# A change to a kernel

A Trainium2 kernel in raw Bass. Each change is traced through the code before it is run; then its result is given, and at the end why.

## The inputs

From the reference program:

~~~python
kernel_name = 'mk_adj_resnorm_d2_adj_256_c4acf1'
~~~

The reference program's inputs, by name, type and shape:

~~~text
x: float32 [128, 128, 256]
adj: float32 [128, 128, 128]
L0_gnn_w_se: float32 [3, 256]
L0_gnn_b_se: float32 [3]
L0_gnn_conv1_w: float32 [256, 256, 1]
L0_gnn_bn1_g: float32 [256]
L0_gnn_bn1_b: float32 [256]
L0_gnn_bn1_m: float32 [256]
L0_gnn_bn1_v: float32 [256]
L0_gnn_conv2_w: float32 [256, 256, 17]
L0_gnn_bn2_g: float32 [256]
L0_gnn_bn2_b: float32 [256]
L0_gnn_bn2_m: float32 [256]
L0_gnn_bn2_v: float32 [256]
L0_gnn_w_msg: float32 [256, 256]
L0_gnn_b_msg: float32 [256]
L0_gnn_w_ih: float32 [768, 512]
L0_gnn_b_ih: float32 [768]
L0_gnn_w_hh: float32 [768, 256]
L0_gnn_b_hh: float32 [768]
L1_gnn_weight: float32 [256, 256]
L1_gnn_bias: float32 [256]
~~~

## The kernel

This version passes the check below. Parts that the changes do not touch are left out, as marked.

~~~python
from contextlib import ExitStack
import concourse.bass as bass
from concourse import mybir
F32 = mybir.dt.float32
F32R = mybir.dt.float32r
ALU = mybir.AluOpType
ACT = mybir.ActivationFunctionType
P = 128
KT = 2
D = KT * P
GB = 4
COLS = GB * P
# ... lines 13 to 28 left out
def wait(engine, semaphore, count):
    if not isinstance(count, int) or count > 0:
        engine.wait_ge(semaphore, count)
def rounded_parts(engine, chain, high, low, value):
    sem, n = chain
    engine.tensor_copy(high, value).then_inc(sem, 1)
    engine.wait_ge(sem, n + 1)
    engine.tensor_tensor(low, value, high.bitcast(F32), ALU.subtract).then_inc(sem, 1)
    return sem, n + 2
def transform_weights_and_rows(nc, taps, tap_dft, xT, conv1_wT, bn1, identity, row_dft, weights_f, spectra):
    with ExitStack() as ctx:
        def sb(name, shape, dt=F32):
            return ctx.enter_context(nc.sbuf_tensor("tr_" + name, shape, dt))
        def sem(name):
            return ctx.enter_context(nc.semaphore("tr_" + name))
        def bank(name):
            return ctx.enter_context(nc.psum_tensor("tr_" + name, [P, COLS], F32))
# ... lines 46 to 56 left out
        tp = [sb(f"taps_parts_{i}", [STACK, COLS], F32R) for i in range(2)]
# ... lines 58 to 67 left out
        w_raw, dft_raw, ident, all_ones, diag, tdft_raw = views
# ... lines 69 to 102 left out
        def _(sp):
            for dst, src in ((w_raw, conv1_wT), (bn[:, 0:4], bn1), (dft_raw, row_dft), (ident, identity),
# ... lines 105 to 134 left out
        def _(pool):
# ... lines 136 to 140 left out
            for n, (to, of, other, op) in enumerate(((3, 3, 4, ALU.add), (3, 3, 5, ALU.pow), (0, 0, 3, ALU.mult),
                                                     (2, 2, 0, ALU.mult), (1, 1, 2, ALU.subtract))):
# ... lines 143 to 147 left out
            def step(q, j, t):
                pool.wait_ge(s_xh, q + 1)
                pool.tensor_tensor(xp[j % 2][1][:], x[j % 2][:], xp[j % 2][0][:].bitcast(F32), ALU.subtract).then_inc(s_xl, 1)
            pairs(pool, step)
        @block.scalar
        def _(act):
            def x_high(q, j, t):
# ... lines 155 to 157 left out
                act.activation(xp[j % 2][0][:], x[j % 2][:], ACT.Copy).then_inc(s_xh, 1)
            def taps_high(q, j, t):
                act.wait_ge(s_t[j % 2], 48 * (2 * t + j // 2 + 1))
                for half in range(2):
                    if later(q, 1):
                        act.wait_ge(s_tm, 2 * (q - 1) + half + 1)
                    act.activation(tp[half][:], raw[j % 2][:, half * COLS:(half + 1) * COLS], ACT.Copy).then_inc(s_th, 1)
# ... lines 165 to 167 left out
            def step(q, j, t):
# ... lines 169 to 176 left out
                for half in range(2):
                    act.wait_ge(s_tm, 2 * q + half + 1)
                    act.activation(spectrum[j % 2][:, half * COLS:(half + 1) * COLS], t_banks[half][0:ROWS, :], ACT.Copy).then_inc(s_te, 1)
# ... lines 180 to 183 left out
        def _(dve):
            dve.wait_ge(s_pool, 3)
            dve.wait_ge(s_bn, 5)
            for n in range(2):
                for k in range(KT):
                    at_ = n * D + k * P
                    dve.tensor_scalar(diag[:, at_:at_ + P], ident, bn[:, n, k:k + 1], None, ALU.mult).then_inc(s_diag, 1)
# ... lines 191 to 197 left out
            for k in range(KT):
                dve.tensor_tensor(w_raw[:, k], w_raw[:, k], b_bank[:, 0:D], ALU.mult).then_inc(s_w, 1)
            dve.tensor_copy(bias[:], b_bank[0:64, D:2 * D]).then_inc(s_w, 1)
            dve.wait_ge(s_w, 9)
            dve.tensor_tensor(bias[32:64, :], b_bank[32:64, D:2 * D], bias[32:64, :].bitcast(F32), ALU.subtract).then_inc(s_w, 1)
            chain = rounded_parts(dve, (s_w, 10), w[0][:], w[1][:], w_raw)
            assert chain[1] == SETUP
            def taps_low(q, j, half):
                dve.wait_ge(s_th, 2 * q + half + 1)
                cols = slice(half * COLS, (half + 1) * COLS)
                dve.tensor_tensor(tp[half][64:STACK, :], raw[j % 2][64:STACK, cols],
                                  tp[half][64:STACK, :].bitcast(F32), ALU.subtract).then_inc(s_tl, 1)
            def spectrum_of(q, j, k):
                dve.wait_ge(s_f, KT * q + k + 1)
                dve.tensor_scalar(spectra[:, k, :, :, bass.ts(q, 2)].rearrange("p r w b -> p b w r"),
                                  f_banks[k][:, 0:2 * WINDOWS * ROWS].rearrange("p (b w r) -> p b w r", b=2, w=WINDOWS),
                                  1.0, None, ALU.mult).then_inc(s_e, 1)
            def step(q, j, t):
                dve.wait_ge(s_hh, q + 1)
                dve.scalar_tensor_tensor(hp[j % 2][1][:].rearrange("p b d -> p (b d)"), c_banks[j % 2][:], 0.0,
                                         hp[j % 2][0][:].rearrange("p b d -> p (b d)").bitcast(F32),
                                         ALU.max, ALU.subtract).then_inc(s_hl, 1)
# ... lines 220 to 231 left out
        def _(pe):
            pe.wait_ge(s_diag, 4)
            for n in range(4):
                mm = nc.tensor.matmul(b_bank[:, n * P:(n + 1) * P], all_ones, diag[:, n * P:(n + 1) * P], start=True, stop=True)
            mm.then_inc(s_bc, 1)
            def conv1(q, j):
# ... lines 238 to 241 left out
                for b in range(2):
# ... lines 243 to 248 left out
                    mm = nc.tensor.matmul(to, ones[:], bias[:], start=False, stop=True)
                mm.then_inc(s_c, 1)
            def dft_of(q, j):
# ... lines 252 to 254 left out
                for k in range(KT):
                    if later(q, 1):
                        pe.wait_ge(s_e, KT * (q - 1) + k + 1)
                    for b in range(2):
                        for n, (l, r) in enumerate(((0, 0), (0, 1), (1, 0))):
                            mm = nc.tensor.matmul(f_banks[k][:, b * size:(b + 1) * size],
                                                  hp[i][l][:, b, k * P:(k + 1) * P], dft[r][:], start=n == 0, stop=n == 2)
                    mm.then_inc(s_f, 1)
# ... lines 263 to 276 left out
def multiply_spectra(nc, spectra, weights_f, products_f):
    with ExitStack() as ctx:
        def sb(name, shape, dt=F32):
            return ctx.enter_context(nc.sbuf_tensor("ms_" + name, shape, dt))
        def sem(name):
            return ctx.enter_context(nc.semaphore("ms_" + name))
# ... lines 283 to 326 left out
        def _(pool):
            def step(f, i, t):
                pool.wait_ge(s_wh, f + 1)
                pool.tensor_tensor(w[i][1][:], w_raw[i][:], w[i][0][:].bitcast(F32), ALU.subtract).then_inc(s_wl, 1)
            frequencies(pool, step)
        @block.scalar
        def _(act):
            def high(f, i, t):
# ... lines 335 to 337 left out
                act.activation(w[i][0][:], w_raw[i][:], ACT.Copy).then_inc(s_wh, 1)
            high(0, 0, 0)
            def step(f, i, t):
                if not (isinstance(f, int) and f + 1 >= FREQS):
                    high(f + 1, 1 - i, t + i)
                for v in range(WINDOWS):
                    act.wait_ge(s_mm, WINDOWS * f + v + 1)
                    wait(act, s_y, 2 * (WINDOWS * f + v))
                    act.activation(b_copy[:], b_banks[v][:], ACT.Copy).then_inc(s_b, 1)
            frequencies(act, step)
        @block.vector
        def _(dve):
            def split(f, v, i):
# ... lines 351 to 354 left out
                dve.tensor_scalar(h[v][0][:], source, 1.0, None, ALU.mult).then_inc(s_hh, 1)
                dve.wait_ge(s_hh, n + 1)
                dve.tensor_tensor(h[v][1][:], source, h[v][0][:].bitcast(F32), ALU.subtract).then_inc(s_hl, 1)
            for v in range(WINDOWS):
                split(0, v, 0)
            def step(f, i, t):
                for v in range(WINDOWS):
# ... lines 362 to 370 left out
                    else:
                        dve.tensor_tensor(y[v][:, 0, :], a_banks[v][:, 0, :], b_copy[:, 1, :], ALU.subtract).then_inc(s_y, 1)
# ... lines 373 to 375 left out
        def _(pe):
            def step(f, i, t):
                pe.wait_ge(s_wl, f + 1)
                for v in range(WINDOWS):
# ... lines 380 to 382 left out
                    for r, bank in ((0, a_banks[v]), (1, b_banks[v])):
                        n = 0
                        for a, b in ((0, 0), (0, 1), (1, 0)):
                            for k in range(KT):
                                mm = nc.tensor.matmul(bank[:], h[v][a][:, k, r, :], w[i][b][:, k], start=n == 0, stop=n == 5)
                                n += 1
                    mm.then_inc(s_mm, 1)
            frequencies(pe, step)
def gated_layer_and_graph_layer(nc, xT, adjT, products_f, inverse_dft, bn2, w_seT, w_msgT, w_ihT, w_hhT, w_l1, se_bias,
                                msg_bias, gate_bias, l1_bias, identity, out):
    with ExitStack() as ctx:
        def sb(name, shape, dt=F32):
            return ctx.enter_context(nc.sbuf_tensor("gl_" + name, shape, dt))
        def sem(name):
            return ctx.enter_context(nc.semaphore("gl_" + name))
        def bank(name):
            return ctx.enter_context(nc.psum_tensor("gl_" + name, [P, COLS], F32))
        def pair(name, shape):
            return [sb(f"{name}_{part}", shape, F32R) for part in ("high", "low")]
        w_se = pair("w_se", [P, KT, SE_ROWS])
        w_msg = pair("w_msg", [P, KT, D])
        w_ih = pair("w_ih", [P, 2 * KT, 3 * D])
        w_hh = pair("w_hh", [P, KT, 3 * D])
        w_1 = pair("w_1", [P, KT, D])
        spectra_in = sb("spectra_in", [ROWS, 4 * WINDOWS, D])
        ident = sb("ident", [P, P])
        bse = sb("se_bias_rows", [P, 1])
        bmsg_raw = sb("bmsg_raw", [P, D])
        bmsg = sb("bmsg", [2 * 32, D], F32R)
        ones_raw = sb("ones_raw2", [2 * 32, P])
        ones = sb("ones_rows2", [2 * 32, P], F32R)
        inv_raw = sb("inverse_raw", [ROWS, WINDOWS, P])
        inv = pair("inverse", [ROWS, WINDOWS, P])
        bn_raw = sb("bn2_raw", [P, 4, KT])
        bl1 = sb("bl1", [P, D])
        bg_raw = sb("bg_raw", [P, 8, KT])
# ... lines 419 to 424 stand in the diff
        yf = [spectra_in[:, 0:2 * WINDOWS], spectra_in[:, 2 * WINDOWS:]]
        yfp = pair("yf", [ROWS, 2 * WINDOWS, D])
        xc = sb("xc", [P, KT, COLS])
        xcp = [pair(f"xc{i}", [P, KT, COLS]) for i in range(2)]
        adj = sb("adj", [P, COLS])
        adj_o = sb("adj_o", [P, COLS])
        adjp = pair("adj", [P, COLS])
        se = sb("se", [P, COLS])
        left = sb("left", [P, COLS])
        right = sb("right", [P, COLS])
        e = sb("e", [P, COLS])
        a = sb("a", [P, COLS])
        ap = pair("a", [P, COLS])
        msgp = pair("msg", [P, KT, COLS])
        nmpp = [pair(f"nmp{i}", [P, KT, COLS]) for i in range(2)]
        r = sb("r", [P, KT, COLS])
        z = sb("zg", [P, KT, COLS])
        n = sb("n", [P, KT, COLS])
        u = sb("u", [P, KT, COLS])
        stats = sb("stats", [P, 2, GB, 6])
        moments = sb("moments", [P, 2, GB, 2])
# ... lines 446 to 452 stand in the diff
        def flat(t):
            return t[:].rearrange("p a b -> p (a b)")[:, 0:3 * D]
        def tile_rows(src, k=None):
            return src.rearrange("(k p) m -> p k m", p=P) if k is None else src[k * P:(k + 1) * P, :]
        first_weights = [([p[:] for p in w_msg], res[:, 0:KT, :], tile_rows(w_msgT)),
                         ([p[:] for p in w_se], e[:, 0:KT * SE_ROWS].rearrange("p (k m) -> p k m", k=KT), tile_rows(w_seT))]
        gate_weights = [([p[:, k, :] for p in w_hh], flat(t), tile_rows(w_hhT, k)) for k, t in enumerate((x2, y))]
        gate_weights += [([p[:, k, :] for p in w_ih], flat(t), tile_rows(w_ihT, k)) for k, t in enumerate((r, z, n, u))]
        gate_weights += [([p[:] for p in w_1], res[:, KT:2 * KT, :], tile_rows(w_l1))]
        all_weights = first_weights + gate_weights
        gate_banks = [bank(f"gate_{i}") for i in range(3)]
        work = [bank(f"work_{i}") for i in range(5)]
        s_load = [sem(f"weights_loaded_{j}") for j in range(len(all_weights))]
        s_wh = sem("weight_high")
# ... lines 467 to 472 stand in the diff
        s_yf = [sem(f"spectra_loaded_{j}") for j in range(2)]
        s_ones = sem("ones_written")
        s_bn = sem("bn2_chain")
        s_adj = sem("adj_loaded")
        s_adjo = sem("adj_o_loaded")
        names = {}
# ... lines 479 to 488 stand in the diff
        block = ctx.enter_context(nc.Block())
        def steps(engine, step):
            def at(g, i):
                def has(k):
                    return 0 <= k < GROUPS
                step(g, i, g // 2, has(g), has(g + 1), has(g - 1), has(g - 2))
            for g in (-1, 0, 1):
                at(g, g % 2)
            with engine.Fori(1, GROUPS // 2 - 1) as t:
                for i in range(2):
                    step(2 * t + i, i, t, True, True, True, True)
            for g in range(GROUPS - 2, GROUPS + 2):
                at(g, g % 2)
        @block.sync
        def _(sp):
            def load_x(g, i):
                sp.dma_start(x[1 - i][:], xT[g + 1].rearrange("k p c -> p k c")).then_inc(s_x[1 - i], 16)
            load_x(-1, 1)
            for j, (_, stage, src) in enumerate(first_weights):
                sp.dma_start(stage, src).then_inc(s_load[j], 16)
            for dst, src in ((ident, identity), (bse, se_bias), (bmsg_raw, msg_bias), (bl1, l1_bias),
# ... lines 510 to 512 left out
            def step(g, i, t, now, ahead, behind, last):
                if ahead:
                    for j in range(2):
                        wait(sp, S["yf_low"], 2 * g + j + 1)
                        sp.dma_start(yf[j], products_f[bass.ts(2 * (g + 1) + j, 2)].rearrange("b w f r o -> (f r) (b w) o")).then_inc(s_yf[j], 16)
                    if now:
                        wait(sp, S["u_done"], KT * g)
                        load_x(g, i)
                    wait(sp, S["a"], g + 1)
                    sp.dma_start(adj[:], adjT[g + 1]).then_inc(s_adj, 16)
                if ahead and not now:
                    for j, (_, stage, src) in enumerate(gate_weights, len(first_weights)):
                        sp.dma_start(stage, src).then_inc(s_load[j], 16)
                if behind:
                    wait(sp, S["adj_low"], g - 1)
                    sp.dma_start(adj_o[:], adjT[g - 1]).then_inc(s_adjo, 16)
                if last:
                    sp.wait_ge(S["res"], GB * (g - 1))
                    sp.dma_start(out[bass.ts(g - 2, GB)].rearrange("b n d -> n b d"), res[:]).then_inc(s_out, 16)
            steps(sp, step)
            sp.wait_ge(s_out, 16 * GROUPS)
        @block.gpsimd
        def _(pool):
            pool.memset(ones_raw[:], 0.0).then_inc(s_init, 1)
            pool.memset(left[:], 0.0).then_inc(s_init, 1)
# ... lines 538 to 548 stand in the diff
            def vectors():
                pool.wait_ge(s_vec, 16 * 7)
                chain = [(3, 3, eps[:, 0:KT], ALU.add), (3, 3, minus_half[:, 0:KT], ALU.pow), (0, 0, bn_raw[:, 3], ALU.mult),
                         (2, 2, bn_raw[:, 0], ALU.mult), (1, 1, bn_raw[:, 2], ALU.subtract)]
                for n_done, (to, of, other, op) in enumerate(chain):
                    pool.tensor_tensor(bn_raw[:, to], bn_raw[:, of], other, op).then_inc(s_bn, 1)
                    pool.wait_ge(s_bn, n_done + 1)
                pool.tensor_tensor(bg[:, 0:2, :], bg_raw[:, 0:2, :], bg_raw[:, 3:5, :], ALU.add).then_inc(s_bg, 1)
                pool.tensor_scalar(bg[:, 2, :], bg_raw[:, 2, :], 1.0, None, ALU.mult).then_inc(s_bg, 1)
                pool.tensor_scalar(bg[:, 3, :], bg_raw[:, 5, :], 1.0, None, ALU.mult).then_inc(s_bg, 1)
                pool.wait_ge(s_bg, 3)
                pool.tensor_scalar(bg[:, 0:2, :], bg[:, 0:2, :], 0.5, None, ALU.mult).then_inc(s_bg, 1)
                pool.wait_ge(s_bg, 4)
            def step(g, i, t, now, ahead, behind, last):
                if behind:
                    pool.wait_ge(S["moments"], GB * g)
                    pool.tensor_tensor(rstd[:, 0, :], moments[:, 0, :, 1], eps[:], ALU.add).then_inc(S["var"], 1)
                    pool.wait_ge(S["var"], g)
                    pool.tensor_tensor(rstd[:, 0, :], rstd[:, 0, :], minus_half[:], ALU.pow).then_inc(S["rstd"], 1)
                if ahead:
                    pool.wait_ge(S["x_high"], g + 2)
                    wait(pool, S["pe_z"], KT * g)
                    pool.tensor_tensor(xp[1 - i][1][:], x[1 - i][:], xp[1 - i][0][:].bitcast(F32), ALU.subtract).then_inc(S["x_low"], 1)
                if ahead and not now:
                    vectors()
                if last:
                    pool.wait_ge(S["ymoments"], GB * (g - 1))
                    pool.tensor_tensor(rstd[:, 1, :], moments[:, 1, :, 1], eps[:], ALU.add).then_inc(S["yvar"], 1)
                    pool.wait_ge(S["yvar"], g - 1)
                    pool.tensor_tensor(rstd[:, 1, :], rstd[:, 1, :], minus_half[:], ALU.pow).then_inc(S["yrstd"], 1)
                if behind:
                    pool.wait_ge(S["x2"], GB * g)
                    wait(pool, S["y"], 2 * (g - 1))
                    for b in range(GB):
                        pool.tensor_tensor(x2b[:, b, :], x2[:, b, :], bl1[:], ALU.add).then_inc(S["x2b"], 1)
                if ahead:
                    pool.wait_ge(S["se"], g + 2)
                    wait(pool, S["pe_dist"], g + 1)
                    pool.tensor_tensor(left[0:SE, :], se[0:SE, :], se[0:SE, :], ALU.add).then_inc(S["left"], 1)
                    pool.tensor_scalar(right[0:SE, :], se[0:SE, :], 1.0, None, ALU.mult).then_inc(S["right"], 1)
                    pool.wait_ge(S["right"], 2 * (g + 1) + 1)
                    pool.tensor_tensor(right[64:64 + SE, :], se[64:64 + SE, :], se[64:64 + SE, :], ALU.mult).then_inc(S["right"], 1)
                    pool.wait_ge(S["right"], 2 * (g + 2))
                if behind:
                    pool.wait_ge(S["adj_high"], g)
                    pool.tensor_tensor(adjp[1][:], adj_o[:], adjp[0][:].bitcast(F32), ALU.subtract).then_inc(S["adj_low"], 1)
                if ahead:
                    pool.wait_ge(S["xc_high"], g + 2)
                    pool.tensor_tensor(xcp[1 - i][1][:], xc[:], xcp[1 - i][0][:].bitcast(F32), ALU.subtract).then_inc(S["xc_low"], 1)
            steps(pool, step)
        @block.scalar
# ... lines 600 to 606 stand in the diff
                def gate_tanh(k):
                    act.wait_ge(S["pe_r"], KT * g + k + 1)
                    if k == 0:
                        wait(act, S["n_done"], KT * g)
                    act.activation(r[:, k, :], gate_banks[k][:], ACT.Tanh, bias=bg[:, 0, k:k + 1], scale=0.5).then_inc(S["r_tanh"], 1)
                def spectra_high(j):
                    act.wait_ge(s_yf[j], 16 * (g + 2))
                    wait(act, S["pe_yf"], 2 * (g + 1) + j)
                    act.activation(yfp[0][:], yf[j], ACT.Copy).then_inc(S["yf_high"], 1)
                def conv_nodes(j):
                    act.wait_ge(S["pe_yf"], 2 * (g + 1) + j + 1)
                    act.activation(xc[:, j, :], work[j][:], ACT.Copy).then_inc(S["conv_nodes"], 1)
                def candidate(k):
                    act.wait_ge(S["n_in"], KT * g + k + 1)
                    if k == 0:
                        wait(act, S["nx"], KT * g)
                    act.activation(n[:, k, :], r[:, k, :], ACT.Tanh, bias=bg[:, 2, k:k + 1]).then_inc(S["n_done"], 1)
                def z_tanh(k):
                    act.wait_ge(S["pe_z"], KT * g + k + 1)
                    if k == 0:
                        wait(act, S["zdiff"], KT * g)
                    act.activation(z[:, k, :], gate_banks[0 if k == 0 else 2][:], ACT.Tanh, bias=bg[:, 1, k:k + 1], scale=0.5).then_inc(S["z_tanh"], 1)
                if now:
                    gate_tanh(0)
                if ahead:
# ... lines 632 to 646 stand in the diff
                    act.wait_ge(S["pe_se"], g + 2)
                    wait(act, S["left"], 2 * (g + 1))
                    wait(act, S["right"], 2 * (g + 1))
                    act.activation(se[0:SE_ROWS, :], work[2][0:SE_ROWS, :], ACT.Identity, bias=bse[0:SE_ROWS, :]).then_inc(S["se"], 1)
                    for h in range(2):
                        act.wait_ge(S["pe_msg"], g + 2)
                        wait(act, S["pe_nmp"], g + 1)
                        act.activation(msgp[0][:, h, :], work[h][:], ACT.Relu).then_inc(S["msg_high"], 1)
                if now:
                    gate_tanh(1)
                if ahead:
                    wait(act, S["xc_low"], g + 1)
                    conv_nodes(0)
                    spectra_high(1)
                    act.wait_ge(S["pe_dist"], g + 2)
                    act.activation(e[:], work[2][:], ACT.Exp).then_inc(S["e"], 1)
                if ahead and not now:
                    weights_high(len(first_weights), len(all_weights))
                    act.wait_ge(s_bg, 4)
                    act.wait_ge(s_bn, 5)
                if behind:
# ... lines 668 to 676 stand in the diff
                    candidate(1)
                if ahead:
                    for k in range(KT):
                        act.wait_ge(S["xc_sum"], KT * (g + 1) + k + 1)
                        act.activation(xc[:, k, :], xc[:, k, :], ACT.Relu, bias=bn_raw[:, 1, k:k + 1]).then_inc(S["xc"], 1)
                    act.wait_ge(S["xc"], KT * (g + 2))
                    wait(act, S["pe_z"], KT * g)
                    act.activation(xcp[1 - i][0][:], xc[:], ACT.Copy).then_inc(S["xc_high"], 1)
                    for k in range(KT):
                        act.wait_ge(S["pe_nmp"], g + 2)
                        act.activation(nmpp[1 - i][0][:, k, :], work[3 + k][:], ACT.Copy).then_inc(S["nmp_high"], 1)
                if now:
                    z_tanh(1)
            steps(act, step)
        @block.vector
        def _(dve):
            def weights_low(start, stop):
                for j in range(start, stop):
                    parts, stage, _ = all_weights[j]
                    dve.wait_ge(s_wh, j + 1)
                    dve.tensor_tensor(parts[1], stage, parts[0].bitcast(F32), ALU.subtract).then_inc(s_wl, 1)
# ... lines 698 to 701 left out
            dve.tensor_copy(ones[:], ones_raw[:]).then_inc(s_small, 1)
            dve.tensor_copy(bmsg[:], bmsg_raw[0:64, :]).then_inc(s_small, 1)
            dve.wait_ge(s_small, 4)
            dve.tensor_tensor(bmsg[32:64, :], bmsg_raw[32:64, :], bmsg[32:64, :].bitcast(F32), ALU.subtract).then_inc(s_small, 1)
            def step(g, i, t, now, ahead, behind, last):
                gate_hn = (1, 2)
                gate_in = (2, 0)
                def reset_and_sum(k):
                    dve.wait_ge(S["r_tanh"], KT * g + k + 1)
                    dve.tensor_scalar(r[:, k, :], r[:, k, :], 0.5, 0.5, ALU.mult, ALU.add).then_inc(S["r_done"], 1)
                    dve.wait_ge(S["r_done"], KT * g + k + 1)
                    dve.wait_ge(S["pe_hn"], KT * g + k + 1)
                    dve.scalar_tensor_tensor(r[:, k, :], gate_banks[gate_hn[k]][:], bg[:, 3, k:k + 1], r[:, k, :], ALU.add, ALU.mult).then_inc(S["rn"], 1)
                    dve.wait_ge(S["rn"], KT * g + k + 1)
                    dve.wait_ge(S["pe_in"], KT * g + k + 1)
                    dve.tensor_tensor(r[:, k, :], gate_banks[gate_in[k]][:], r[:, k, :], ALU.add).then_inc(S["n_in"], 1)
                def spectra_low(j):
                    dve.wait_ge(S["yf_high"], 2 * (g + 1) + j + 1)
                    dve.tensor_tensor(yfp[1][:], yf[j], yfp[0][:].bitcast(F32), ALU.subtract).then_inc(S["yf_low"], 1)
                def blend(k, group, i):
# ... lines 722 to 727 stand in the diff
                    dve.tensor_scalar(z[:, k, :], z[:, k, :], 0.5, 0.5, ALU.mult, ALU.add).then_inc(S["z_done"], 1)
                    dve.wait_ge(S["z_done"], KT * group + k + 1)
                    dve.wait_ge(S["diff"], KT * group + k + 1)
                    dve.tensor_tensor(u[:, k, :], z[:, k, :], u[:, k, :], ALU.mult).then_inc(S["zdiff"], 1)
                    dve.wait_ge(S["zdiff"], KT * group + k + 1)
                    dve.wait_ge(S["nx"], KT * group + k + 1)
                    dve.tensor_tensor(u[:, k, :], u[:, k, :], n[:, k, :], ALU.add).then_inc(S["u_done"], 1)
                def norm_stats(which, source, stats_sem, moments_sem, group):
                    for b in range(GB):
                        dve.bn_stats(stats[:, which, b, :], source(b)).then_inc(S[stats_sem], 1)
                    dve.wait_ge(S[stats_sem], GB * (group + 1))
                    dve.memset(carrier[:], 0.0)
                    for b in range(GB):
                        dve.bn_aggr(moments[:, which, b, :], stats[:, which, b, :]).then_inc(S[moments_sem], 1)
                if last:
                    dve.wait_ge(S["pe_out"], g - 1)
                    wait(dve, S["x2b"], GB * (g - 1))
                    wait(dve, S["res"], GB * (g - 2))
                    for h in range(2):
                        dve.tensor_tensor(y[:, 2 * h:2 * h + 2, :].rearrange("p b d -> p (b d)"), work[h][:],
                                          x2b[:, 2 * h:2 * h + 2, :].rearrange("p b d -> p (b d)"), ALU.add).then_inc(S["y"], 1)
                    dve.wait_ge(S["y"], 2 * (g - 1))
                    norm_stats(1, lambda b: y[:, b, :], "ystats", "ymoments", g - 2)
                if behind:
                    dve.wait_ge(S["pe_uT"], g)
                    norm_stats(0, lambda b: work[b // 2][:, (b % 2) * D:(b % 2 + 1) * D], "stats", "moments", g - 1)
# ... lines 754 to 761 stand in the diff
                                          moments[:, 0, b, 0:1], rstd[:, 0, b:b + 1], ALU.subtract, ALU.mult).then_inc(S["x2"], 1)
                if last:
                    dve.wait_ge(S["yrstd"], g - 1)
                    wait(dve, s_out, 16 * (g - 2))
                    for b in range(GB):
                        dve.tensor_scalar(res[:, b, :], y[:, b, :], moments[:, 1, b, 0:1], rstd[:, 1, b:b + 1],
# ... lines 768 to 777 stand in the diff
                    wait(dve, S["pe_dist"], g + 1)
                    dve.scalar_tensor_tensor(left[32:32 + SE, :], se[32:32 + SE, :], -1.0, se[32:32 + SE, :], ALU.mult, ALU.mult).then_inc(S["left"], 1)
                    for h in range(2):
                        dve.wait_ge(S["msg_high"], KT * (g + 1) + h + 1)
                        dve.scalar_tensor_tensor(msgp[1][:, h, :], work[h][:], 0.0, msgp[0][:, h, :].bitcast(F32), ALU.max, ALU.subtract).then_inc(S["msg_low"], 1)
                if ahead:
                    spectra_low(1)
                    dve.wait_ge(S["e"], g + 2)
                    dve.wait_ge(s_adj, 16 * (g + 2))
                    dve.tensor_tensor(a[:], e[:], adj[:], ALU.mult).then_inc(S["a"], 1)
                    dve.wait_ge(S["a"], g + 2)
                    dve.tensor_copy(ap[0][:], a[:]).then_inc(S["a_high"], 1)
# ... lines 790 to 803 stand in the diff
                    dve.wait_ge(S["pe_convT"], g + 2)
                    dve.wait_ge(S["x_high"], g + 2)
                    for k in range(KT):
                        dve.scalar_tensor_tensor(xc[:, k, :], work[k][:], bn_raw[:, 0, k:k + 1], x[1 - i][:, k, :], ALU.mult, ALU.add).then_inc(S["xc_sum"], 1)
                    for k in range(KT):
                        dve.wait_ge(S["nmp_high"], KT * (g + 1) + k + 1)
                        dve.tensor_tensor(nmpp[1 - i][1][:, k, :], work[3 + k][:], nmpp[1 - i][0][:, k, :].bitcast(F32), ALU.subtract).then_inc(S["nmp_low"], 1)
                if now:
                    blend(1, g, i)
            steps(dve, step)
# ... lines 814 to 820 stand in the diff
                    mm = nc.tensor.matmul(out_, l, r_, start=j == 0, stop=j == len(calls) - 1 and not more)
                return mm
            def step(g, i, t, now, ahead, behind, last):
                def weight(w, k, m):
                    return [p[:, k, m * P:(m + 1) * P] for p in w]
                def rows(pair_, k):
                    return [p[:, k, :] for p in pair_]
                def x_terms(m):
                    return [(weight(w_hh, k, m), rows(xp[i], k)) for k in range(KT)]
                def in_terms(m):
                    return ([(weight(w_ih, k, m), rows(xcp[i], k)) for k in range(KT)]
                            + [(weight(w_ih, KT + k, m), rows(nmpp[i], k)) for k in range(KT)])
                def gate_r(k):
                    if k == 0:
                        pe.wait_ge(S["xc_low"], g + 1)
                        pe.wait_ge(S["nmp_low"], KT * (g + 1))
                        wait(pe, S["n_in"], KT * g)
                    else:
                        pe.wait_ge(S["rn"], KT * g + 1)
                    products(gate_banks[k][:], x_terms(k) + in_terms(k)).then_inc(S["pe_r"], 1)
                def gate_n(k):
                    if k == 1:
                        pe.wait_ge(S["n_in"], KT * g + 1)
                    else:
                        wait(pe, S["r_tanh"], KT * g)
                    products(gate_banks[1 + k][:], x_terms(2 * KT + k)).then_inc(S["pe_hn"], 1)
                    if k == 1:
                        pe.wait_ge(S["z_tanh"], KT * g + 1)
                    else:
                        wait(pe, S["z_tanh"], KT * g)
                    products(gate_banks[2 * (1 - k)][:], in_terms(2 * KT + k)).then_inc(S["pe_in"], 1)
                def gate_z(k):
                    if k == 0:
                        pe.wait_ge(S["r_tanh"], KT * g + 1)
                    else:
                        pe.wait_ge(S["rn"], KT * g + 2)
                    products(gate_banks[0 if k == 0 else 2][:], x_terms(KT + k) + in_terms(KT + k)).then_inc(S["pe_z"], 1)
                def transform_back(j):
                    if j == 0:
                        pe.wait_ge(S["msg_low"], KT * (g + 2))
                    pe.wait_ge(S["yf_low"], 2 * (g + 1) + j + 1)
                    spectra = [p[:].rearrange("r (b w) o -> r w b o", w=WINDOWS) for p in yfp]
                    products(work[j][:].rearrange("p (b o) -> p b o", b=2),
                             [([p[:, v, :] for p in inv], [p[:, v] for p in spectra]) for v in range(WINDOWS)]).then_inc(S["pe_yf"], 1)
# ... lines 865 to 871 stand in the diff
                        cols = slice(b * P, (b + 1) * P)
                        mm = products(work[b // 2][:, (b % 2) * D:(b % 2 + 1) * D],
                                      [([p[:, cols] for p in adjp], [p[:, b, :] for p in supp])])
                    mm.then_inc(S["pe_out"], 1)
                if now:
                    gate_r(0)
                if behind:
                    pe.wait_ge(S["u_done"], KT * g)
                    if last:
                        pe.wait_ge(S["y"], 2 * (g - 1))
                    elif now:
                        pe.wait_ge(S["xc_sum"], KT * (g + 1))
                    for b in range(GB):
                        for k in range(KT):
                            at = (b % 2) * D + k * P
                            mm = nc.tensor.transpose(work[b // 2][:, at:at + P], u[:, k, b * P:(b + 1) * P], ident[:])
                    mm.then_inc(S["pe_uT"], 1)
# ... lines 889 to 902 stand in the diff
                    wait(pe, S["e"], g + 1)
# ... lines 904 to 910 stand in the diff
                        products(to, [([p[:, k, b * P:(b + 1) * P] for p in xn], [p[:, k, :] for p in w_msg]) for k in range(KT)], more=True)
                        mm = nc.tensor.matmul(to, ones[:], bmsg[:], start=False, stop=True)
                    mm.then_inc(S["pe_msg"], 1)
                if now:
                    gate_r(1)
                if ahead:
                    transform_back(0)
                    pe.wait_ge(S["left"], 2 * (g + 2))
                    pe.wait_ge(S["right"], 2 * (g + 2))
                    for b in range(GB):
# ... lines 921 to 931 stand in the diff
                if now:
                    gate_n(1)
                if ahead:
                    pe.wait_ge(S["conv_nodes"], 2 * (g + 2))
                    for k in range(KT):
                        for b in range(GB):
                            at = (b % 2) * D + k * P
                            mm = nc.tensor.transpose(work[k][:, b * P:(b + 1) * P], xc[:, b // 2, at:at + P], ident[:])
                    mm.then_inc(S["pe_convT"], 1)
# ... lines 941 to 947 stand in the diff
                            d0 = (b % 2) * D + k * P
                            mm = products(work[3 + k][:, cols],
                                          [([p[:, b // 2, d0:d0 + P] for p in msgp], [p[:, cols] for p in ap])])
                    mm.then_inc(S["pe_nmp"], 1)
                if now:
                    gate_z(1)
            steps(pe, step)
def _fourier_constants():
    import numpy as np
    def waves(at, sign):
        angle = 2 * np.pi * ((at[:, None] * np.arange(FREQS)) % WINDOW) / WINDOW
        both = np.stack([np.cos(angle), sign * np.sin(angle)], axis=2)
        both[:, 0, 1] = np.cos(np.pi * at)
        return both.reshape(len(at), ROWS)
    taps = waves(np.arange(TAPS), 1)
    bits = taps.astype(np.float32).view(np.uint32) & np.uint32(0xFFFFF000)
    high = bits.view(np.float32)
    tap_dft = np.zeros((STACK, ROWS), np.float32)
    tap_dft[0:TAPS] = high
    tap_dft[64:64 + TAPS] = high
# ... lines 968 to 980 left out
def _layouts(inputs):
# ... lines 982 to 997 left out
    return {
        "xT": x.reshape(GROUPS, GB, P, KT, P).transpose(0, 3, 4, 1, 2).reshape(GROUPS, KT, P, COLS),
        "adjT": adj.reshape(GROUPS, GB, P, P).transpose(0, 3, 1, 2).reshape(GROUPS, P, COLS),
# ... lines 1001 to 1016 left out
def kernel(**inputs):
# ... lines 1018 to 1024 left out
    out = nc.dram_tensor("out", (GROUPS * GB, P, D), F32, kind="ExternalOutput").ap()
    weights_f = nc.dram_tensor("weights_f", (ROWS, D * D), F32, kind="Internal").ap()
    products_f = nc.dram_tensor("products_f", (GROUPS * GB, WINDOWS, FREQS, 2, D), F32, kind="Internal").ap()
# ... lines 1028 to 1036 left out
~~~

## The check

Each version is built for the chip and then run in the instruction-level simulator with its race detector on. The run must end, and the outputs must be finite and agree with the reference within bounds. A version can fail by a data race, a semaphore race, a deadlock, NaN or inf, wrong values, a read of memory that it has not written, or a refusal by the build. The simulator fills memory that was never written with NaN and refuses most reads of bytes that still belong to an earlier tile. The race detector takes semaphore waits and drains, with what follows from them, as order. Queue order serves between TensorE's matmuls and transposes, except in the row-tile case below; on another engine it does not order a compute instruction's write after an earlier compute instruction's read, whatever the distance. It also counts as data races, when nothing orders them, two engines on one PSUM bank and 32-partition quadrant, reads included; two matmuls from different row tiles of one tiling mode into one bank and quadrant; and two Pool instructions in which different Q7 cores both read or both write the same 16 partitions, the cores being counted from each operand's start partition. A wait on an engine's compute instruction covers its earlier compute instructions. Most reads of SBUF or PSUM bytes last written under another tensor's name are refused, padding included.

## Change 1, to the kernel above

~~~diff
--- before.py
+++ after.py
@@ -419,6 +419,7 @@
         bg = sb("bg", [P, 4, KT])
         minus_half = sb("minus_half2", [P, GB])
         eps = sb("eps", [P, GB])
+        mean_matrix = sb("mean_matrix", [P, P])
         carrier = sb("wait_carrier", [P, 1])
         x = [sb(f"x_{i}", [P, KT, COLS]) for i in range(2)]
         xp = [pair(f"x{i}", [P, KT, COLS]) for i in range(2)]
@@ -446,7 +447,7 @@
         rstd = sb("rstd", [P, 2, GB])
         x2 = sb("x2", [P, GB, D])
         x2b = sb("x2b", [P, GB, D])
-        x2p = pair("x2", [P, KT, COLS])
+        up = pair("u", [P, KT, COLS])
         supp = pair("sup", [P, GB, D])
         y = sb("y2", [P, GB, D])
         res = sb("res", [P, GB, D])
@@ -467,6 +468,8 @@
         s_small = sem("small_constants_split")
         s_vec = sem("vectors_loaded")
         s_wl = sem("weight_low")
+        s_mean = sem("w_1_mean")
+        s_centred = sem("w_1_centred")
         s_init = sem("constants_ready")
         s_bg = sem("gate_bias_chain")
         s_x = [sem(f"x_loaded_{i}") for i in range(2)]
@@ -479,10 +482,10 @@
         for name in ("x_high", "x_low", "yf_high", "yf_low", "xc_sum", "xc", "xc_high", "xc_low", "se", "left", "right", "e", "a", "a_high",
                      "a_low", "adj_high", "adj_low", "msg_high", "msg_low", "nmp_high", "nmp_low",
                      "r_tanh", "r_done", "z_tanh", "z_done", "rn", "n_in", "n_done", "diff", "zdiff", "nx",
-                     "u_done", "stats", "moments", "var", "rstd", "x2", "x2b", "x2T_high", "x2T_low",
+                     "u_done", "stats", "moments", "var", "rstd", "x2", "x2b", "u_high", "u_low",
                      "sup_high", "sup_low", "y", "ystats", "ymoments", "yvar", "yrstd", "res",
                      "pe_se", "pe_msg", "pe_dist", "pe_nmp", "pe_r", "pe_hn", "pe_in", "pe_z",
-                     "pe_yf", "conv_nodes", "pe_convT", "pe_uT", "pe_x2T", "pe_sup", "pe_out"):
+                     "pe_yf", "conv_nodes", "pe_convT", "pe_uT", "pe_sup", "pe_out"):
             names[name] = sem("q_" + name)
         S = names
         s_out = sem("out_stored")
@@ -538,11 +541,12 @@
             pool.memset(right[:], 0.0).then_inc(s_init, 1)
             pool.memset(minus_half[:], -0.5).then_inc(s_init, 1)
             pool.memset(eps[:], EPS).then_inc(s_init, 1)
-            pool.wait_ge(s_init, 5)
+            pool.memset(mean_matrix[:], 1.0 / D).then_inc(s_init, 1)
+            pool.wait_ge(s_init, 6)
             pool.memset(left[64:64 + SE, :], -1.0).then_inc(s_init, 1)
-            pool.wait_ge(s_init, 6)
+            pool.wait_ge(s_init, 7)
             pool.memset(right[32:32 + SE, :], 1.0).then_inc(s_init, 1)
-            pool.wait_ge(s_init, 7)
+            pool.wait_ge(s_init, 8)
             for r in range(2):
                 pool.memset(ones_raw[32 * r:32 * r + 1, :], 1.0).then_inc(s_ones, 1)
                 pool.wait_ge(s_ones, r + 1)
@@ -600,7 +604,10 @@
         def _(act):
             def weights_high(start, stop):
                 for j in range(start, stop):
-                    act.wait_ge(s_load[j], 16)
+                    if j == len(all_weights) - 1:
+                        act.wait_ge(s_centred, KT)
+                    else:
+                        act.wait_ge(s_load[j], 16)
                     act.activation(all_weights[j][0][0], all_weights[j][1], ACT.Copy).then_inc(s_wh, 1)
             weights_high(0, len(first_weights))
             def step(g, i, t, now, ahead, behind, last):
@@ -632,15 +639,15 @@
                     act.wait_ge(s_x[1 - i], 16 * (t + 1 + i))
                     wait(act, S["pe_z"], KT * g)
                     act.activation(xp[1 - i][0][:], x[1 - i][:], ACT.Copy).then_inc(S["x_high"], 1)
+                if behind:
+                    act.wait_ge(S["u_done"], KT * g)
+                    wait(act, S["pe_sup"], g - 1)
+                    act.activation(up[0][:], u[:], ACT.Copy).then_inc(S["u_high"], 1)
                 if now:
                     candidate(0)
                     z_tanh(0)
                 if ahead:
                     spectra_high(0)
-                if behind:
-                    for k in range(KT):
-                        act.wait_ge(S["pe_x2T"], g)
-                        act.activation(x2p[0][:, k, :], work[3 + k][:], ACT.Copy).then_inc(S["x2T_high"], 1)
                 if ahead:
                     if not now:
                         act.wait_ge(s_vec, 16 * 7)
@@ -668,9 +675,11 @@
                     act.wait_ge(s_adjo, 16 * g)
                     wait(act, S["pe_out"], g - 1)
                     act.activation(adjp[0][:], adj_o[:], ACT.Copy).then_inc(S["adj_high"], 1)
-                    for h in range(2):
-                        act.wait_ge(S["pe_sup"], g)
-                        act.activation(supp[0][:, 2 * h:2 * h + 2, :].rearrange("p b d -> p (b d)"), work[3 + h][:], ACT.Copy).then_inc(S["sup_high"], 1)
+                    act.wait_ge(S["pe_sup"], g)
+                    act.wait_ge(S["rstd"], g)
+                    for b in range(GB):
+                        act.activation(supp[0][:, b, :], work[3 + b // 2][:, (b % 2) * D:(b % 2 + 1) * D], ACT.Identity,
+                                       scale=rstd[:, 0, b:b + 1]).then_inc(S["sup_high"], 1)
                 if ahead:
                     conv_nodes(1)
                 if now:
@@ -722,6 +731,7 @@
                     dve.wait_ge(S["n_done"], KT * group + k + 1)
                     if k == 0:
                         wait(dve, S["pe_uT"], group)
+                        wait(dve, S["u_low"], group)
                     dve.tensor_tensor(u[:, k, :], x[i][:, k, :], n[:, k, :], ALU.subtract).then_inc(S["diff"], 1)
                     dve.tensor_tensor(n[:, k, :], x[i][:, k, :], n[:, k, :], ALU.add).then_inc(S["nx"], 1)
                     dve.wait_ge(S["z_tanh"], KT * group + k + 1)
@@ -754,8 +764,9 @@
                 if now:
                     reset_and_sum(0)
                 if behind:
+                    dve.wait_ge(S["u_high"], g)
+                    dve.tensor_tensor(up[1][:], u[:], up[0][:].bitcast(F32), ALU.subtract).then_inc(S["u_low"], 1)
                     dve.wait_ge(S["rstd"], g)
-                    wait(dve, S["pe_x2T"], g - 1)
                     wait(dve, S["x2b"], GB * (g - 1))
                     for b in range(GB):
                         dve.tensor_scalar(x2[:, b, :], work[b // 2][:, (b % 2) * D:(b % 2 + 1) * D],
@@ -768,10 +779,6 @@
                                           ALU.subtract, ALU.mult).then_inc(S["res"], 1)
                 if now:
                     blend(0, g, i)
-                if behind:
-                    for k in range(KT):
-                        dve.wait_ge(S["x2T_high"], KT * (g - 1) + k + 1)
-                        dve.tensor_tensor(x2p[1][:, k, :], work[3 + k][:], x2p[0][:, k, :].bitcast(F32), ALU.subtract).then_inc(S["x2T_low"], 1)
                 if ahead:
                     spectra_low(0)
                     dve.wait_ge(S["se"], g + 2)
@@ -790,14 +797,19 @@
                     dve.wait_ge(S["a_high"], g + 2)
                     dve.tensor_tensor(ap[1][:], a[:], ap[0][:].bitcast(F32), ALU.subtract).then_inc(S["a_low"], 1)
                 if ahead and not now:
+                    dve.wait_ge(s_mean, 1)
+                    for k in range(KT):
+                        dve.tensor_tensor(all_weights[-1][1][:, k], all_weights[-1][1][:, k], gate_banks[1][:, 0:D], ALU.subtract).then_inc(s_centred, 1)
                     weights_low(len(first_weights), len(all_weights))
                     dve.wait_ge(s_wl, len(all_weights))
                     dve.wait_ge(s_bn, 5)
                 if behind:
-                    for h in range(2):
-                        dve.wait_ge(S["sup_high"], KT * (g - 1) + h + 1)
-                        dve.tensor_tensor(supp[1][:, 2 * h:2 * h + 2, :].rearrange("p b d -> p (b d)"), work[3 + h][:],
-                                          supp[0][:, 2 * h:2 * h + 2, :].rearrange("p b d -> p (b d)").bitcast(F32), ALU.subtract).then_inc(S["sup_low"], 1)
+                    for b in range(GB):
+                        if b % 2 == 0:
+                            dve.wait_ge(S["sup_high"], GB * (g - 1) + b + 2)
+                        dve.scalar_tensor_tensor(supp[1][:, b, :], work[3 + b // 2][:, (b % 2) * D:(b % 2 + 1) * D],
+                                                 rstd[:, 0, b:b + 1], supp[0][:, b, :].bitcast(F32),
+                                                 ALU.mult, ALU.subtract).then_inc(S["sup_low"], 1)
                 if now:
                     reset_and_sum(1)
                 if ahead:
@@ -814,7 +826,7 @@
         @block.tensor
         def _(pe):
             pe.wait_ge(s_wl, len(first_weights))
-            pe.wait_ge(s_init, 7)
+            pe.wait_ge(s_init, 8)
             def products(out_, pairs, more=False):
                 calls = [c for l, r_ in pairs for c in ((l[0], r_[0]), (l[0], r_[1]), (l[1], r_[0]))]
                 for j, (l, r_) in enumerate(calls):
@@ -865,7 +877,7 @@
                 if isinstance(g, int) and g == 0:
                     pe.wait_ge(s_wl, len(all_weights))
                 if last:
-                    pe.wait_ge(S["sup_low"], KT * (g - 1))
+                    pe.wait_ge(S["sup_low"], GB * (g - 1))
                     pe.wait_ge(S["adj_low"], g - 1)
                     wait(pe, S["xc_sum"], KT * (min(g + 1, GROUPS) if isinstance(g, int) else g + 1))
                     for b in range(GB):
@@ -889,14 +901,6 @@
                 if now:
                     gate_n(0)
                     gate_z(0)
-                if behind:
-                    pe.wait_ge(S["x2"], GB * g)
-                    if now:
-                        pe.wait_ge(S["nmp_low"], KT * (g + 1))
-                    for k in range(KT):
-                        for b in range(GB):
-                            mm = nc.tensor.transpose(work[3 + k][:, b * P:(b + 1) * P], x2[:, b, k * P:(k + 1) * P], ident[:])
-                    mm.then_inc(S["pe_x2T"], 1)
                 if ahead:
                     xn = xp[1 - i]
                     pe.wait_ge(S["x_low"], g + 2)
@@ -904,7 +908,9 @@
                     products(work[2][0:SE_ROWS, :], [([p[:, k, :] for p in w_se], rows(xn, k)) for k in range(KT)]).then_inc(S["pe_se"], 1)
                     if not now:
                         pe.wait_ge(s_small, 5)
-                    if not behind:
+                    if behind:
+                        pe.wait_ge(S["x2"], GB * g)
+                    else:
                         wait(pe, S["xc_sum"], KT * (g + 1))
                     for b in range(GB):
                         to = work[b // 2][:, (b % 2) * D:(b % 2 + 1) * D]
@@ -921,11 +927,16 @@
                         cols = slice(b * P, (b + 1) * P)
                         mm = nc.tensor.matmul(work[2][:, cols], left[0:SE_ROWS, cols], right[0:SE_ROWS, cols], start=True, stop=True)
                     mm.then_inc(S["pe_dist"], 1)
+                if ahead and not now:
+                    pe.wait_ge(s_load[-1], 16)
+                    for k in range(KT):
+                        mm = nc.tensor.matmul(gate_banks[1][:, 0:D], mean_matrix[:], all_weights[-1][1][:, k], start=k == 0, stop=k == KT - 1)
+                    mm.then_inc(s_mean, 1)
                 if behind:
-                    pe.wait_ge(S["x2T_low"], KT * g)
+                    pe.wait_ge(S["u_low"], g)
                     for b in range(GB):
                         mm = products(work[3 + b // 2][:, (b % 2) * D:(b % 2 + 1) * D],
-                                      [([p[:, k, b * P:(b + 1) * P] for p in x2p], [p[:, k, :] for p in w_1]) for k in range(KT)])
+                                      [([p[:, k, b * P:(b + 1) * P] for p in up], [p[:, k, :] for p in w_1]) for k in range(KT)])
                     mm.then_inc(S["pe_sup"], 1)
                 if ahead:
                     transform_back(1)
@@ -941,7 +952,7 @@
                     pe.wait_ge(S["a_low"], g + 2)
                     pe.wait_ge(S["msg_low"], KT * (g + 2))
                     if behind:
-                        pe.wait_ge(S["sup_low"], KT * g)
+                        pe.wait_ge(S["sup_low"], GB * g)
                     for k in range(KT):
                         for b in range(GB):
                             cols = slice(b * P, (b + 1) * P)
~~~

### Trace

1. Hunks in order.
- `mean_matrix` [P, P] F32 added; `x2p` replaced by `up` of the same shape.
- Semaphores `s_mean`, `s_centred`, `u_high`, `u_low` added; `x2T_*`, `pe_x2T` dropped.
- Pool: new memset, `s_init` counts up by one.
- ACT `weights_high`: last weight waits on `s_centred`.
- ACT: `up[0]` copied from `u`; `x2p[0]` copy from `work[3+k]` removed.
- ACT: `supp[0]` in four scaled pieces after `rstd`.
- DVE `blend`: new wait on `u_low`.
- DVE: `up[1]` split added; `pe_x2T` wait and `x2p[1]` block removed.
- DVE: `w_1` stage centred from `gate_banks[1]`; `supp[1]` in four pieces.
- PE: `s_init` 8; `sup_low` counts KT to GB; x2 transposes removed with their `x2` and `nmp_low` waits; `x2` wait moved before the msg matmuls; mean matmuls; sup product from `up`.

2. Values. Before, sup was ((u − mean)·rstd) @ W1. Now it is rstd·(u @ (W1 − column mean)). The subtracted term is Σu·colmean = mean_u·ΣW, which matches. `mean_matrix` holds 1/256 and the two matmuls sum 2×128 rows, so every partition gets the column mean. `u[:, k, bP:]` has features on partitions, the layout `x2p` had. The output has nodes on partitions, so `rstd[:, 0, b]` is the right scale. The algebra holds.

3. `s_init`. Six memsets precede `wait_ge(s_init, 6)`, then 7 and 8 follow. PE waits for 8, which covers `mean_matrix`. Other `s_init` waiters, if any, sit in omitted lines.

4. Operands. The mean matmul has F32 on both sides, as the `all_ones`/`diag` matmul does, and writes 256 fp32 columns in one bank. ACT takes a [128,1] pointer scale on a PSUM input. The DVE `scalar_tensor_tensor` has one PSUM tensor input, and its SBUF scalar and SBUF tensor both start at partition 0. All are legal. SBUF grows by 512 B per partition; the total cannot be formed.

5. Centring at g = −1. The chain is `s_load[-1]` 16, PE mean, `s_mean` 1, DVE subtract, `s_centred` 2, ACT high, `s_wh`, DVE low. Can it cycle? The mean follows `pe_dist`, which needs only `left` and `right`, both issued earlier. ACT reaches `weights_high` after `e`. DVE's `a` needs `e` and precedes the `s_mean` wait. PE's `transform_back(1)` needs `yf_low` 2, issued before it. There is no cycle. `gate_banks[1]` is next written at g = 0, behind `pe.wait_ge(s_wl, len(all_weights))`, which follows the DVE reads.

6. `up` and `u`. ACT waits `u_done` KT·g and `pe_sup` g−1, the last reader of `up[0]` on PE. DVE's earlier read of `up[0]` precedes that same `pe_sup` through `u_low`. `up[1]` is written after `u_high` g, which carries both waits. `blend(0, g)` waits `u_low` g, so `u` is overwritten only after both copies. `blend(1)` follows in the same queue. These hold at g = 1 (2, 0, 1) and at g = GROUPS.

7. ACT stalls? At step g the `u_high` waits name work of step g−1: `blend(1, g−1)` needs `z_tanh(1)`, the last item of ACT's previous step. `rstd` g needs `moments`, then `pe_uT` g, all earlier. No wait is circular.

8. `sup_high` and `sup_low`. At g = 1 DVE waits 2 before b = 0, 1 (bank `work[3]`) and 4 before b = 2, 3 (bank `work[4]`). ACT's b = 2, 3 touch `work[4]` while DVE reads `work[3]`, so the banks differ. PE's out product waits GB·(g−1), and nmp waits GB·g. The counts agree.

9. Rewrite of `rstd[:, 0]`. Pool at g+1 waits `moments` GB·(g+1). DVE issues those after `sup_low` of step g, so its reads are covered, and ACT's reads through the `sup_high` waits.

10. Removed PE block. Its `x2` wait guarded `work[0]`, `work[1]` and is restored before msg. At g = GROUPS there is no msg; `pe_out` at the next step waits `sup_low`, which DVE issues after `x2`. The removed DVE `pe_x2T` wait guarded a reader that is gone.

11. The `nmp_low` wait also went. Who now first overwrites `work[3]`, `work[4]`? The sup product of step g, against DVE's `nmp_low` reads of step g−1. `gate_r(0)` still has `pe.wait_ge(S["nmp_low"], KT * (g + 1))` when `now`. At g = GROUPS, step g−1 had no nmp, and the earlier reads were covered then. The sup reads of step g−1 precede `u_low` g on DVE, and ACT's precede them. Closed.

12. The `x2T_low` wait became `u_low`. What else did it carry? On DVE the old block followed `x2`, `res` and `blend(0)`. In steps with `ahead`, PE waits `msg_low` in `transform_back(0)` before the sup product, which is later on DVE than all three. In steps without `ahead`, g = GROUPS−1 and GROUPS, that cover is absent, so each later access needs its own order.

13. Tail, PE. After `pe_sup` at g = GROUPS−1 come `gate_n(1)` and `gate_z(1)`. `gate_n(1)` waits `n_in` and `z_tanh` KT·g+1. It writes bank 2 (last read by `n_in` k = 0) and bank 0 (last read by `z_tanh` 0). `gate_z(1)` waits `rn` KT·g+2 for bank 2. `gate_r(1)` waits `rn` KT·g+1 for bank 1. Each bank has its own wait.

14. Tail, ACT and DVE. `supp[0]` is rewritten after `wait(act, S["pe_out"], g - 1)`; `supp[1]` follows through `sup_high`. ACT lost its `pe_x2T` wait, which carried `x2` of step g. Its next instruction, `se`, has own waits, and `msg_high` waits `pe_msg`, which carries `x2`. ACT's reads of `work[3+]` never meet DVE's `x2` reads of `work[0]`, `work[1]`.

15. `x2` rewrite. DVE keeps `wait(dve, S["x2b"], GB * (g - 1))` for Pool's reads. Its write of `moments[:, 0]` at g+1 follows its own `x2` reads of step g, and queue order alone would not serve. The wait on `stats` in `norm_stats` names later DVE instructions, which covers the earlier ones. Pool's read of `moments` is covered by DVE's `rstd` wait.

16. `pe_uT` writes `work[0]`, `work[1]` and reads `u` while ACT reads `u`: two SBUF reads, no conflict. `pe_se` writes `work[2]` under the `e` wait and lost only preceding `x2` and `nmp_low` waits, which concerned other banks. The `x_low` wait before it stands.

17. Semaphore meaning. Each new semaphore has one incrementing engine. `u_low` runs 1 to GROUPS, and `blend` at group 0 skips the wait. `u_high` advances only after `pe_sup` g−1, which follows DVE's wait on the previous count. Inside `Fori`, `wait` takes register counts unconditionally, none negative for g ≥ 2.

18. Precision. `supp[0]` rounds work·rstd to F32R and `supp[1]` takes the fp32 product minus it, so the pair sums to the product. The centred weights are split after centring. The error stays near the earlier level.

19. Weighing. No certain fault was found. The riskiest new access is the sup product overwriting `work[3]`, `work[4]` without the removed waits; it is closed by the `nmp_low` wait in `gate_r(0)` and by `pe.wait_ge(S["u_low"], g)`. The residual risk lies in omitted lines. The forecast is a pass.

Verdict before the run: it passes the check (chance of passing: 82 in 100).

### Result

The version passed the check.

## Why change 1 passed

A near version failed with a data race:

~~~text
PsumBankConflict: PSUM bank conflict (core 0): DVE READ(gl_work_3) and the earlier Activation READ(gl_work_3) both use PSUM bank 6, partitions 0-31, and nothing orders them: the earlier instruction is Activation instruction #563 and engine DVE is only synchronized with Activation instructions through #562.
Prior Instruction I-2474 : ACT Activation out=[dt.float32r@gl_sup_high_set+256:[[1024, 128], [1, 256]]] in=[dt.float32@gl_work_3_set+256:[[512, 128], [1, 256]], 0, dt.float32@gl_rstd_set+1:[[8, 128], [1, 1]], 0] func=ActivationFunctionType.Identity  update:S[gl_q_sup_high]++1
[cut]
~~~

From that version to this one:

~~~diff
--- before.py
+++ after.py
@@ -806,5 +806,6 @@
                 if behind:
                     for b in range(GB):
-                        dve.wait_ge(S["sup_high"], GB * (g - 1) + b + 1)
+                        if b % 2 == 0:
+                            dve.wait_ge(S["sup_high"], GB * (g - 1) + b + 2)
                         dve.scalar_tensor_tensor(supp[1][:, b, :], work[3 + b // 2][:, (b % 2) * D:(b % 2 + 1) * D],
                                                  rstd[:, 0, b:b + 1], supp[0][:, b, :].bitcast(F32),
~~~

The change splits the evacuation of the sup product from two whole-bank copies into four half-bank pieces: `work[3 + b // 2][:, (b % 2) * D:(b % 2 + 1) * D]`. Pieces 0 and 1 share `work[3]`; pieces 2 and 3 share `work[4]`. ACT and DVE both read each piece.

The deciding rule, from the check and the Trainium skill's page "PSUM — Partial Sum Buffer": two engines on one bank and quadrant collide, read against read and at disjoint columns. The message agrees.

The line that holds it is `dve.wait_ge(S["sup_high"], GB * (g - 1) + b + 2)` at even `b`. At g = 1 DVE waits for 2 before touching `work[3]` and for 4 before `work[4]`, so ACT has finished each bank first.

The near version waited `+ b + 1`, which is 1 at b = 0. DVE could read `gl_work_3` while ACT's second piece was unordered. The message names that piece: I-2474 reads `gl_work_3_set+256` with `gl_rstd_set+1`, so b = 1, instruction #563, with DVE synchronized through #562. The DVE instruction is cut off; it is likely the b = 0 `sup_low` read. The original kernel was safe with `+ h + 1` because each ACT copy covered a whole bank. A chip run is not run.

The trace in hindsight. Step 8 decided it: waits of 2 and 4 at g = 1, one per bank.

Step 5 is false at "which needs only `left` and `right`": the order before `pe_dist` also includes `transform_back(0)`, waiting on `msg_low` 2 and `yf_low` 1; DVE issues both before its `s_mean` wait, so no cycle follows. Step 7 is loose at "all earlier", which holds only as issue order: `moments` of step g is issued in step g, not before it, though ahead of DVE's `u_high` wait.

Step 3 rested on left-out `s_init` waiters, step 4 on an unformed SBUF total, step 18 on an estimate. The pass settles the first two for the build and the simulator; of the third it shows only that the outputs agree with the reference within bounds.

To carry over. When a whole-bank PSUM evacuation shared by ScalarE and VectorE is split into column pieces, check that the second engine's wait counts every piece the first engine reads from that bank, not just the matching piece.
